# Rescheduled w2 quantisation pieces, Strassen weight sums split between GpSimd and VectorE, and a longer lag in the final combine/out-projection pipeline

A Trainium2 kernel in raw Bass for eight cores, reviewed for correctness before it was run.

## The reference

~~~python
import numpy as np
import jax
import jax.numpy as jnp
def _softmax(x, axis=-1):
    return jax.nn.softmax(x, axis=axis)
def _gelu(x):
    return jax.nn.gelu(x, approximate=True)
def _silu(x):
    return jax.nn.silu(x)
def _sigmoid(x):
    return jax.nn.sigmoid(x)
def _layernorm(x, axis=-1, eps=1e-5):
    m = jnp.mean(x, axis=axis, keepdims=True)
    v = jnp.var(x, axis=axis, keepdims=True)
    return (x - m) / jnp.sqrt(v + eps)
def _scatter_add(tgt, idx, src, axis=0):
    return tgt.at[idx].add(src)
def _segment_sum(src, seg, n):
    return jax.ops.segment_sum(src, seg, n)
kernel_name = 'mk_recurrent_d1_jaxref_2048_e0c6b1'
def setup_inputs(seed: int = 0):
    np.random.seed(seed)
    _w = jnp.asarray
    def _L0_attn_setup():
        import jax, jax.numpy as jnp
        import numpy as np
        D_STATE = 16
        DT_RANK = 6
        EPS = 1e-05
        def layer_norm(x, w, b):
            mu = jnp.mean(x, axis=-1, keepdims=True)
            var = jnp.mean((x - mu) ** 2, axis=-1, keepdims=True)
            return (x - mu) * jax.lax.rsqrt(var + EPS) * w + b
        def selective_scan(u, delta, A, Bp, Cp, Dp):
            delta_A = jnp.exp(jnp.einsum('bld,dn->bldn', delta, A))
            delta_B_u = jnp.einsum('bld,bln,bld->bldn', delta, Bp, u)
            Bsz, L, D = u.shape
            def step(x, inp):
                dA_t, dBu_t, C_t = inp
                x = dA_t * x + dBu_t
                y = jnp.einsum('bdn,bn->bd', x, C_t)
                return (x, y)
            x0 = jnp.zeros((Bsz, D, D_STATE), dtype=u.dtype)
            xs = (jnp.swapaxes(delta_A, 0, 1), jnp.swapaxes(delta_B_u, 0, 1), jnp.swapaxes(Cp, 0, 1))
            _, ys = jax.lax.scan(step, x0, xs)
            y = jnp.swapaxes(ys, 0, 1)
            return y + u * Dp
        def ssm(x, x_proj_W, dt_proj_W, dt_proj_b, A_log, D_param):
            A = -jnp.exp(A_log.astype(jnp.float32))
            dbc = x @ x_proj_W.T
            delta_r = dbc[..., :DT_RANK]
            Bp = dbc[..., DT_RANK:DT_RANK + D_STATE]
            Cp = dbc[..., DT_RANK + D_STATE:]
            delta = jax.nn.softplus(delta_r @ dt_proj_W.T + dt_proj_b) * 0.001
            return selective_scan(x, delta, A, Bp, Cp, D_param.astype(jnp.float32))
        key = jax.random.key(seed)
        ks = jax.random.split(key, 10)
        B, L, C, Din = (16, 2048, 2048, 96)
        A = jnp.tile(jnp.arange(1, D_STATE + 1, dtype=jnp.float32)[None, :], (Din, 1))
        return {'feat_patch': jax.random.normal(ks[0], (B, L, C), dtype=jnp.float32), 'ln_w': jnp.ones((C,), jnp.float32), 'ln_b': jnp.zeros((C,), jnp.float32), 'in_proj_W': jax.random.normal(ks[1], (Din, C), jnp.float32) * (1.0 / np.sqrt(C)), 'conv_w': jax.random.normal(ks[2], (Din, 1, 3), jnp.float32) * 0.3, 'conv_b': jnp.zeros((Din,), jnp.float32), 'x_proj_W': jax.random.normal(ks[3], (DT_RANK + 2 * D_STATE, Din), jnp.float32) * (1.0 / np.sqrt(Din)), 'dt_proj_W': jax.random.normal(ks[4], (Din, DT_RANK), jnp.float32) * (1.0 / np.sqrt(DT_RANK)), 'dt_proj_b': jnp.zeros((Din,), jnp.float32), 'A_log': jnp.log(A), 'D_param': jnp.ones((Din,), jnp.float32), 'out_proj_W': jax.random.normal(ks[5], (C, Din), jnp.float32) * (1.0 / np.sqrt(Din))}
    _L0_attn_in = _L0_attn_setup()
    def _L0_ffn_setup():
        import jax, jax.numpy as jnp
        import numpy as np
        EPS = 1e-05
        def act_quant(x):
            scale = 127.0 / jnp.clip(jnp.max(jnp.abs(x), axis=-1, keepdims=True), EPS)
            return jnp.clip(jnp.round(x * scale), -128.0, 127.0) / scale
        def weight_quant(w):
            scale = 1.0 / jnp.clip(jnp.mean(jnp.abs(w)), EPS)
            return jnp.clip(jnp.round(w * scale), -1.0, 1.0) / scale
        def bitlinear(x, w):
            return jnp.einsum('bsd,hd->bsh', act_quant(x), weight_quant(w))
        key = jax.random.key(seed)
        k0, k1, k2, k3 = jax.random.split(key, 4)
        d_model, hidden_dim = (2048, 5632)
        B, S = (4, 2048)
        x = jax.random.normal(k0, (B, S, d_model), dtype=jnp.float32)
        std = 0.02
        w1 = jax.random.normal(k1, (hidden_dim, d_model), dtype=jnp.float32) * std
        w2 = jax.random.normal(k2, (d_model, hidden_dim), dtype=jnp.float32) * std
        w3 = jax.random.normal(k3, (hidden_dim, d_model), dtype=jnp.float32) * std
        return {'x': x, 'w1': w1, 'w2': w2, 'w3': w3}
    _L0_ffn_in = _L0_ffn_setup()
    _d = {
        "L0_attn_feat_patch": _L0_attn_in["feat_patch"],
        "L0_attn_ln_w": _L0_attn_in["ln_w"],
        "L0_attn_ln_b": _L0_attn_in["ln_b"],
        "L0_attn_in_proj_W": _L0_attn_in["in_proj_W"],
        "L0_attn_conv_w": _L0_attn_in["conv_w"],
        "L0_attn_conv_b": _L0_attn_in["conv_b"],
        "L0_attn_x_proj_W": _L0_attn_in["x_proj_W"],
        "L0_attn_dt_proj_W": _L0_attn_in["dt_proj_W"],
        "L0_attn_dt_proj_b": _L0_attn_in["dt_proj_b"],
        "L0_attn_A_log": _L0_attn_in["A_log"],
        "L0_attn_D_param": _L0_attn_in["D_param"],
        "L0_attn_out_proj_W": _L0_attn_in["out_proj_W"],
        "L0_ffn_w1": _L0_ffn_in["w1"],
        "L0_ffn_w2": _L0_ffn_in["w2"],
        "L0_ffn_w3": _L0_ffn_in["w3"],
    }
    _x0 = _d["L0_attn_feat_patch"]
    _d["L0_attn_feat_patch"] = jax.random.normal(jax.random.fold_in(jax.random.key(seed), 1), (8, 2048, 2048), dtype=_x0.dtype)
    del _x0
    return _d
def reference(L0_attn_feat_patch, L0_attn_ln_w, L0_attn_ln_b, L0_attn_in_proj_W, L0_attn_conv_w, L0_attn_conv_b, L0_attn_x_proj_W, L0_attn_dt_proj_W, L0_attn_dt_proj_b, L0_attn_A_log, L0_attn_D_param, L0_attn_out_proj_W, L0_ffn_w1, L0_ffn_w2, L0_ffn_w3):
    def _L0_attn_ref(feat_patch, ln_w, ln_b, in_proj_W, conv_w, conv_b, x_proj_W, dt_proj_W, dt_proj_b, A_log, D_param, out_proj_W):
        import jax, jax.numpy as jnp
        import numpy as np
        D_STATE = 16
        DT_RANK = 6
        EPS = 1e-05
        def layer_norm(x, w, b):
            mu = jnp.mean(x, axis=-1, keepdims=True)
            var = jnp.mean((x - mu) ** 2, axis=-1, keepdims=True)
            return (x - mu) * jax.lax.rsqrt(var + EPS) * w + b
        def selective_scan(u, delta, A, Bp, Cp, Dp):
            delta_A = jnp.exp(jnp.einsum('bld,dn->bldn', delta, A))
            delta_B_u = jnp.einsum('bld,bln,bld->bldn', delta, Bp, u)
            Bsz, L, D = u.shape
            def step(x, inp):
                dA_t, dBu_t, C_t = inp
                x = dA_t * x + dBu_t
                y = jnp.einsum('bdn,bn->bd', x, C_t)
                return (x, y)
            x0 = jnp.zeros((Bsz, D, D_STATE), dtype=u.dtype)
            xs = (jnp.swapaxes(delta_A, 0, 1), jnp.swapaxes(delta_B_u, 0, 1), jnp.swapaxes(Cp, 0, 1))
            _, ys = jax.lax.scan(step, x0, xs)
            y = jnp.swapaxes(ys, 0, 1)
            return y + u * Dp
        def ssm(x, x_proj_W, dt_proj_W, dt_proj_b, A_log, D_param):
            A = -jnp.exp(A_log.astype(jnp.float32))
            dbc = x @ x_proj_W.T
            delta_r = dbc[..., :DT_RANK]
            Bp = dbc[..., DT_RANK:DT_RANK + D_STATE]
            Cp = dbc[..., DT_RANK + D_STATE:]
            delta = jax.nn.softplus(delta_r @ dt_proj_W.T + dt_proj_b) * 0.001
            return selective_scan(x, delta, A, Bp, Cp, D_param.astype(jnp.float32))
        residual = feat_patch
        x = layer_norm(feat_patch, ln_w, ln_b)
        x = x @ in_proj_W.T
        x_ncl = jnp.swapaxes(x, 1, 2)
        x_ncl = jax.lax.conv_general_dilated(x_ncl, conv_w, window_strides=(1,), padding=((1, 1),), dimension_numbers=('NCH', 'OIH', 'NCH'), feature_group_count=96)
        x_ncl = x_ncl + conv_b[None, :, None]
        x = jnp.swapaxes(x_ncl, 1, 2)
        x = jax.nn.silu(x)
        y = ssm(x, x_proj_W, dt_proj_W, dt_proj_b, A_log, D_param)
        out = y @ out_proj_W.T
        return out + residual
    def _L0_ffn_ref(x, w1, w2, w3):
        import jax, jax.numpy as jnp
        import numpy as np
        EPS = 1e-05
        def act_quant(x):
            scale = 127.0 / jnp.clip(jnp.max(jnp.abs(x), axis=-1, keepdims=True), EPS)
            return jnp.clip(jnp.round(x * scale), -128.0, 127.0) / scale
        def weight_quant(w):
            scale = 1.0 / jnp.clip(jnp.mean(jnp.abs(w)), EPS)
            return jnp.clip(jnp.round(w * scale), -1.0, 1.0) / scale
        def bitlinear(x, w):
            return jnp.einsum('bsd,hd->bsh', act_quant(x), weight_quant(w))
        h = jax.nn.silu(bitlinear(x, w1)) * bitlinear(x, w3)
        return bitlinear(h, w2)
    x = L0_attn_feat_patch
    xn = _layernorm(x, axis=-1)
    s = _L0_attn_ref(xn, L0_attn_ln_w, L0_attn_ln_b, L0_attn_in_proj_W, L0_attn_conv_w, L0_attn_conv_b, L0_attn_x_proj_W, L0_attn_dt_proj_W, L0_attn_dt_proj_b, L0_attn_A_log, L0_attn_D_param, L0_attn_out_proj_W)
    g = _silu(_L0_ffn_ref(xn, L0_ffn_w1, L0_ffn_w2, L0_ffn_w3))
    x = x + s * g
    return x
~~~

## The kernel before

This version passed the check below.

Parts that the change does not touch are left out, as marked.

~~~python
import numpy as np
from contextlib import ExitStack
import concourse.bass as bass
import concourse.mybir as mybir
from concourse.bass_utils import run_bass_kernel_spmd
F32 = mybir.dt.float32
BF16 = mybir.dt.bfloat16
I16 = mybir.dt.int16
F8 = mybir.dt.float8e4
F16 = mybir.dt.float16
AF = mybir.ActivationFunctionType
ALU = mybir.AluOpType
AXX = mybir.AxisListType.X
L = 2048
C = 2048
H = 5632
D = 96
NST = 16
RK = 6
EPS = 1e-5
NT = L // 128
NCC = C // 128
HB = 512
NHB = H // HB
NK2 = H // 128
EARLY = 5
WN = float(H * C)
NX = 5
NSTG = 4
HP = H // 4
HL = L // 2
NB = 6
NG = 8
UNITS = [("a", hb, t) for hb in range(EARLY) for t in range(NT)]
# ... lines 35 to 43 left out
NU = len(UNITS)
UI = {u: i for i, u in enumerate(UNITS)}
AORD = {u: i for i, u in enumerate([x for x in UNITS if x[0] == "a"])}
BORD = {u: i for i, u in enumerate([x for x in UNITS if x[0] == "b"])}
UB = [x for x in UNITS if x[0] == "b"]
NEARLY = EARLY * NT
REP = 8
# ... lines 51 to 58 left out
WBLK = [("1", hb) for hb in range(EARLY)] + [("3", hb) for hb in W3EARLY]
for _hb in range(EARLY, NHB):
    WBLK += [("1", _hb), ("3", _hb)]
WIDX = {b: i for i, b in enumerate(WBLK)}
def units_of(b):
    return [UI[("a" if b[0] == "1" else "b", b[1], t)] for t in range(NT)]
FIRST_U = {min(units_of(b)): b for b in WBLK}
END_U = {b: max(units_of(b)) for b in WBLK}
PRO = [[] for _ in range(NT)]
AFTER = [[] for _ in range(NU)]
PIECES = []
def _put(where, piece):
    PIECES.append(piece)
    where.append(len(PIECES) - 1)
_m1 = [("m", "1", b, q) for b in range(1, NHB) for q in range(4)]
for _t in range(1, NT - 1):
    for _ in range((_t * 33) // 14 - ((_t - 1) * 33) // 14):
        _put(PRO[_t], _m1.pop(0))
TAIL = []
for _k in "vvvmmmv":
# ... lines 79 to 81 left out
for _q in range(4):
    _put(D1, ("d", "1", 0, _q))
_m3 = [("m", "3", b, q) for b in range(NHB) if b != W3FIRST for q in range(4)]
_m3 += [("d", "3", W3FIRST, q) for q in range(4)]
_q1 = [("q", "1", hb, q) for hb in range(1, EARLY) for q in range(4)]
_free = [u for u in range(75) if not (u % 16 in (2, 5, 8, 11) and u < 64)]
_pick = {_free[(i * (len(_free) - 1)) // 43] for i in range(44)}
for _u in range(75):
    if _u % 16 in (2, 5, 8, 11) and _u < 64:
        _put(AFTER[_u], _q1.pop(0))
    elif _u in _pick:
        _put(AFTER[_u], _m3.pop(0))
U_SUM3 = 76
U_FIN3 = 77
U_QD3 = 77
D3 = [p for p in range(len(PIECES)) if PIECES[p][:2] == ("d", "3")]
_q3 = [("q", "3", hb, q) for hb in W3EARLY[1:] for q in range(4)]
_q3 += [("q", m, EARLY, q) for m in "13" for q in range(4)]
for _i in range(24):
    _put(AFTER[U2B + 1 + 3 * _i], _q3.pop(0))
assert not _q1 and not _q3 and not _m3
_m2 = [("m", "2", k, 0) for k in range(NK2)]
_q2 = [("q", "2", k, 0) for k in range(NK2)]
for _hb in range(EARLY, NHB):
    _q = [("q", m, _hb + 1, q) for m in "13" for q in range(4)] if _hb + 1 < NHB else []
    for _t in range(NT):
        _w = AFTER[UI[("b", _hb, _t)]]
        if _q and _t in (0, 1, 3, 4, 6, 7, 9, 10):
            _put(_w, _q.pop(0))
        if _hb < EARLY + 3:
            _n = 1 if _m2 and _t < 15 else 0
            for _ in range(_n):
                _put(_w, _m2.pop(0))
        elif _hb < NHB - 1:
            _n = 1 if _t >= 1 and len(_q2) > (30 if _hb == NHB - 3 else 15) else 0
            for _ in range(_n):
                _put(_w, _q2.pop(0))
        elif _t <= 7:
            for _ in range(2):
                if _q2:
                    _put(_w, _q2.pop(0))
    assert not _q
assert not _m2 and not _q2
U_SUM2 = UI[("b", EARLY + 2, NT - 1)]
U_TOT2 = U_SUM2 + 2
NP = len(PIECES)
PASS_DONE = {}
QORD = {}
MPASS = {}
_n = 0
for _t in range(NT):
    for _p in PRO[_t]:
        _n += 1
        PASS_DONE[_p] = _n
for _p in TAIL:
    if PIECES[_p][0] == "m":
        _n += 1
        PASS_DONE[_p] = _n
VSUM = {p: i for i, p in enumerate(p for p in TAIL if PIECES[p][0] == "v")}
_n += 2
MPASS["1"] = _n
for _p in D1:
    _n += 1
    PASS_DONE[_p] = _n
    QORD[_p] = len(QORD)
for _u in range(NU):
    for _p in AFTER[_u]:
        if PIECES[_p][0] == "d":
            continue
        _n += 1
        PASS_DONE[_p] = _n
        if PIECES[_p][0] == "q":
            QORD[_p] = len(QORD)
        else:
            MPASS[PIECES[_p][1]] = _n
    if _u == U_QD3:
        for _p in D3:
            _n += 1
            PASS_DONE[_p] = _n
            QORD[_p] = len(QORD)
PASS_END = _n
NQ = len(QORD)
QPIECE = {PIECES[p][1:]: p for p in QORD}
KH = NK2 // 2
QH = KH // 2
SPILL_P = {QPIECE[("2", k, 0)]: k for k in range(KH, NK2)}
SPILL_SLOT = {s: [p for p in SPILL_P if p % NSTG == s] for s in range(NSTG)}
N_RB = KH - 2
NP2 = NT // 2
NQD = 2 * NP2
P1, P6, P2, P7, P5, P3, P4 = range(1, 8)
W_U2, W_11, W_U3, W_U4, W_22, W_12, W_21 = range(1, 8)
LASTREAD = {P6: W_U2, P2: W_11, P7: W_U3, P5: W_22, P3: W_12, P4: W_21}
NM1 = 7 * NQD
NPS = 8
def m_read(m):
    return 7 * (m // 7) + LASTREAD[m % 7 + 1]
def pair_done(P):
    return 14 * (P + 1) if P < NP2 else NM1 + 8 * (P - NP2 + 1)
def h_tile(n):
    t = (n % (2 * NT)) // 2
    return t, (n // (2 * NT)) * KH * 128 + (n % 2) * HP
NHP = 4 * NT
U_SPL, U_DU, U_BC0 = 20, 26, 34
U_SC0, SCD = 84, 5
SCAN_AT = {U_SC0 + SCD * s: s for s in range(2 * NST)}
EXP_AT = {}
# ... lines 189 to 193 left out
def build_core_program():
    nc = bass.Bass("TRN2", target_bir_lowering=False)
    dr = {}
    def din(name, shp, dt=F32, kind="ExternalInput"):
        dr[name] = nc.dram_tensor(name, list(shp), dt, kind=kind).ap()
# ... lines 199 to 221 left out
    SB = lambda n, shp, dt=F32: es.enter_context(nc.sbuf_tensor(n, list(shp), dt))
    SEM = lambda n: es.enter_context(nc.semaphore(n))
# ... lines 224 to 256 left out
    WS = {"1": 0, "3": 1, "2": 2}
# ... lines 258 to 293 left out
    KB = 256
# ... lines 295 to 311 left out
    HT = [qx2[:, 12 * 1024:12 * 1024 + 2 * KH * 128], qx2[:, 24 * 1024:24 * 1024 + 2 * KH * 128]]
    S = lambda j: qx2[:, 18 * 1024 + j * QH * 128:18 * 1024 + (j + 1) * QH * 128]
# ... lines 314 to 321 left out
    def w2c(k):
        if k < KH:
            return at8[:, k * 2048:(k + 1) * 2048]
        i = k - KH
        if i < 8:
            return wq[:, i * 2048:(i + 1) * 2048]
# ... lines 328 to 333 left out
        return at8[:, 40 * 1024 + (i - N_RB) * 2048:40 * 1024 + (i - N_RB + 1) * 2048]
    B11 = lambda i: w2c(i)[:, 0:1024]
    B12 = lambda i: w2c(i)[:, 1024:2048]
    B21 = lambda i: w2c(QH + i)[:, 0:1024]
    B22 = lambda i: w2c(QH + i)[:, 1024:2048]
    xo = lambda t: at[:, (t % 2) * 2048:(t % 2 + 1) * 2048]
    pt = lambda t: at[:, 24 * KB + (t % 2) * 2048:24 * KB + (t % 2 + 1) * 2048]
    gg = lambda v: sh[:, (v % 3) * HB:(v % 3 + 1) * HB]
    rr = lambda v: sh[:, (3 + v % 3) * HB:(4 + v % 3) * HB]
    cs = lambda q, i: gs(4 * (q % 2) + i)
    E_21, E_22, E_12, E_11 = range(4)
    ps = [es.enter_context(nc.psum_tensor(f"ps{i}", [128, 512], F32)) for i in range(8)]
# ... lines 346 to 368 left out
    s_thr = SEM("s_thr")
    s_q2 = SEM("s_q2")
    s_w2s = [SEM(f"s_w2s{i}") for i in range(NSTG)]
    s_mm = SEM("s_mm")
    s_ea = SEM("s_ea")
    s_eb = SEM("s_eb")
# ... lines 375 to 378 left out
    s_u = SEM("s_u")
    s_pj = SEM("s_pj")
    s_pje = SEM("s_pje")
    s_bcs = SEM("s_bcs")
    s_sp = SEM("s_sp")
    s_du = SEM("s_du")
    s_ex = SEM("s_ex")
    s_bl = [SEM(f"s_bl{i}") for i in range(2)]
    s_cl = [SEM(f"s_cl{i}") for i in range(2)]
    s_bm = SEM("s_bm")
    s_sc = SEM("s_sc")
    s_yp = SEM("s_yp")
    s_ya = SEM("s_ya")
    s_hc = SEM("s_hc")
    s_ht = [SEM(f"s_ht{i}") for i in range(2)]
    s_tf = SEM("s_tf")
    s_sf = SEM("s_sf")
    s_op = SEM("s_op")
    s_w2l = SEM("s_w2l")
    s_w2x = SEM("s_w2x")
    s_mf = SEM("s_mf")
    s_dv = SEM("s_dv")
    s_ac = SEM("s_ac")
    s_pa = [SEM(f"s_pa{i}") for i in range(2)]
    s_pl = [SEM(f"s_pl{i}") for i in range(2)]
    s_cb = SEM("s_cb")
    s_po = SEM("s_po")
    s_g = SEM("s_g")
    s_ev = SEM("s_ev")
    s_xo = [SEM(f"s_xo{i}") for i in range(2)]
    s_o = [SEM(f"s_o{i}") for i in range(2)]
    NCST = 10
    def bank_wait(eng, i):
# ... lines 412 to 421 left out
    def _(sy):
        def first_x(t):
            sy.dma_start(out=xt(t), in_=dr["x"][t * 128:(t + 1) * 128, :]
                         ).then_inc(s_xf[t], 16)
        for t in range(NX):
            first_x(t)
        def slot_wait(o):
            if o in VSUM:
                sy.wait_ge(s_vs, VSUM[o] + 1)
            elif o in SPILL_P:
                sy.wait_ge(s_w2s[o % NSTG], 16 * (SPILL_SLOT[o % NSTG].index(o) + 1))
            elif o < NP:
                sy.wait_ge(s_pc, PASS_DONE[o])
            else:
                sy.wait_ge(s_pc, PASS_END + (o - NP) + 1)
        def load_piece(p):
            kind, m, b, q = PIECES[p]
            if p >= NSTG:
                slot_wait(p - NSTG)
            src = dr["w2T"][b] if m == "2" else wsrc[m][b, q]
            sy.dma_start(out=stg_s(p), in_=src).then_inc(s_stg[p % NSTG], 16)
        def load_h(n):
            t, col = h_tile(n)
            if n < 2:
                slot_wait(max(p for p in range(NP) if p % NSTG == n))
            else:
                sy.wait_ge(s_pc, PASS_END + n - 1)
            if n % 2 == 0:
                g = gslot_b(BORD[("b", EARLY if n < 2 * NT else NHB - 1, t)])
                sy.wait_ge(s_gs[g % NG], 16 * (nstore(g) + 1))
            sy.dma_start(out=hst_s(n), in_=dr["h_scr"][t * 128:(t + 1) * 128, col:col + HP]
                         ).then_inc(s_stg[n % 2], 16)
        def turn_h(n):
            P = n // 4
            sy.wait_ge(s_q2, NQ + n + 1)
            if n % 4 == 0 and P >= 2:
                sy.wait_ge(s_mf, pair_done(P - 2))
            if n < 4:
                sy.wait_ge(s_mm, UI[("b", NHB - 1, 8)] + 1)
            elif n < 8:
                sy.wait_ge(s_mm, UI[("b", NHB - 1, 14)] + 1)
            sy.dma_start_transpose(
                out=Ah(P, n // 2 % 2, n % 2).rearrange("p (a b) -> p a b", b=128),
                in_=i16_s(NQ + n)[:, 0:HP].bitcast(F16)
            ).then_inc(s_ht[n % 2], 16)
        def load_x(t):
            if t >= 2:
                sy.wait_ge(s_o[t % 2], 64 * (t // 2))
            sy.dma_start(out=xo(t), in_=dr["x"][t * 128:(t + 1) * 128, :]
                         ).then_inc(s_xo[t % 2], 16)
            for i in range(2):
                sy.wait_ge(s_pa[i], 64 * (t // 2 + 1))
            if t >= 2:
                sy.wait_ge(s_ev, 4 * (t - 2) + 4)
            sy.dma_start(out=pt(t), in_=dr["part_scr"][t * 128:(t + 1) * 128, :]
                         ).then_inc(s_pl[t % 2], 16)
        for t in range(NT):
            for p in PRO[t]:
                load_piece(p)
            if t == 0:
                sy.dma_start(out=inproj_sb, in_=dr["inprojT"][:]).then_inc(s_cst, 16)
                for src, dst in (("lnw", lnw_sb), ("lnb", lnb_sb),
                                 ("Alog", A_sb[:]), ("Dp", Dp_c),
                                 ("convw", sm[0:D, 0:3]), ("convb", convb_c),
                                 ("dtb", dtb_c), ("xprojT", xprojT_sb[:]),
                                 ("dtT", dtT_sb[2 * NST:2 * NST + RK, :])):
                    sy.dma_start(out=dst, in_=dr[src][:]).then_inc(s_cst, 16)
        for p in TAIL + D1:
            load_piece(p)
        for u in range(NU):
            for p in AFTER[u]:
                load_piece(p)
            kind, hb, t = UNITS[u]
            if kind == "b" and hb == NHB - 1 and t >= 9:
                n = t - 9
                if t == 9:
                    load_h(0)
                    load_h(1)
                turn_h(n)
                load_h(n + 2)
        for n in range(7, NHP):
            if n == 4 * (NP2 + 1):
                sy.wait_ge(s_mf, NM1)
                for i in range(KH - N_RB):
                    sy.dma_start(out=w2c(KH + N_RB + i), in_=dr["w2q_scr"][KH + N_RB + i]
                                 ).then_inc(s_w2x, 16)
                sy.dma_start(out=outproj_sb, in_=dr["outprojT"][:]).then_inc(s_op, 16)
                load_x(0)
            P = n // 4 - NP2 - 1
            if n % 4 == 0 and P >= 0:
                load_x(2 * P + 1)
            turn_h(n)
            if n + 2 < NHP:
                load_h(n + 2)
            if n % 4 == 3 and P >= 0:
                load_x(2 * P + 2)
        load_x(NT - 1)
        for i in range(2):
            sy.wait_ge(s_o[i], 64 * (NT // 2))
    @blk.gpsimd
    def _(g):
        g.memset(sm[:, 8:9], EPS)
        g.memset(sm[:, 9:10], EPS * EPS)
        g.memset(sm[0:D, 7:8], 1.0)
        iob = sh[:, 0:128]
        g.iota(iob, [[1, 128]], channel_multiplier=-1,
               allow_small_or_imprecise_dtypes=True)
        g.drain()
        g.tensor_single_scalar(ident, iob, 0.0, ALU.is_equal)
        g.drain()
        g.tensor_copy(identb, ident)
        g.memset(onesm[:], 1.0)
        g.drain()
        g.tensor_copy(th[:, 15:16], sm[:, 8:9]).then_inc(s_gset, 1)
        for t in range(NX, NT):
            g.wait_ge(s_zt, 4 * (t - NX) + 4)
            g.wait_ge(s_qi, t - NX + 1)
            g.dma_start(out=xt(t), in_=dr["x"][t * 128:(t + 1) * 128, :]
                        ).then_inc(s_x[t % NX], 16)
        def load_bc(s):
# ... lines 542 to 545 left out
            if s >= 2:
                g.wait_ge(s_yp, s - 1)
                g.wait_ge(s_ya, s - 1)
            g.dma_start(out=Bn(s), in_=dr["bc_scr"][:, n:n + 1, half(s)]
                        .to_broadcast([REP, D // REP, HL])).then_inc(s_bl[s % 2], 16)
            g.dma_start(out=Cn(s), in_=dr["bc_scr"][:, NST + n:NST + n + 1, half(s)]
                        .to_broadcast([REP, D // REP, HL])).then_inc(s_cl[s % 2], 16)
        def add_y(s):
# ... lines 554 to 556 left out
        for u in range(NU):
            kind, hb, t = UNITS[u]
            if u == 0:
                g.wait_ge(s_pje, 4)
                g.wait_ge(s_stg[D1[-1] % NSTG], 16 * (D1[-1] // NSTG + 1))
                for r in range(REP):
                    g.dma_start(out=dr["bc_scr"][r, 0:2 * NST], in_=bcd_sb[0:2 * NST, :]
                                ).then_inc(s_bcs, 16)
            if u == U_BC0:
# ... lines 566 to 568 left out
                g.wait_ge(s_bl[s % 2], 16 * (s // 2 + 1))
                g.tensor_tensor(Bn(s), Bn(s), du[:, half(s)], ALU.mult
                                ).then_inc(s_bm, 1)
                if s >= 1:
                    add_y(s - 1)
                if s + 1 < 2 * NST:
                    load_bc(s + 1)
            if u == U_SC0 + SCD * 2 * NST:
                add_y(2 * NST - 1)
            if u >= 2:
                for p in AFTER[u - 2]:
                    if p in SPILL_P:
                        g.wait_ge(s_q2, QORD[p] + 1)
                        g.dma_start(out=dr["w2q_scr"][SPILL_P[p]], in_=stg8(p)
                                    ).then_inc(s_w2s[p % NSTG], 16)
        g.wait_ge(s_mm, NU)
        for i in range(NSTG):
            g.wait_ge(s_w2s[i], 16 * len(SPILL_SLOT[i]))
        g.wait_ge(s_pc, PASS_END)
        for i in range(2):
            for w in range(4):
                g.dma_start(out=w2c(KH + 4 * i + w), in_=dr["w2q_scr"][KH + 4 * i + w]
                            ).then_inc(s_w2l, 16)
        def store_part(q, e, i, h):
            t, cb = 2 * (q // 2) + i, q % 2 + 2 * h
            g.dma_start(out=dr["part_scr"][t * 128:(t + 1) * 128, cb * 512:(cb + 1) * 512],
                        in_=cs(q, e)).then_inc(s_pa[q % 2], 16)
        for q in range(NQD):
            if 1 <= q <= 4:
                for i in range(8 + 3 * (q - 1), 8 + 3 * q):
                    g.dma_start(out=w2c(KH + i), in_=dr["w2q_scr"][KH + i]
                                ).then_inc(s_w2l, 16)
            g.wait_ge(s_dv, 7 * q + W_11)
            store_part(q, E_11, 0, 0)
            g.wait_ge(s_dv, 7 * q + W_22)
            store_part(q, E_22, 1, 1)
            g.wait_ge(s_dv, 7 * q + W_12)
            store_part(q, E_12, 0, 1)
            g.wait_ge(s_dv, 7 * q + W_21)
            store_part(q, E_21, 1, 0)
        for v in range(4 * NT):
            t, cb = v // 4, v % 4
            g.wait_ge(s_ev, v + 1)
            g.dma_start(out=dr["out"][t * 128:(t + 1) * 128, cb * 512:(cb + 1) * 512],
                        in_=xo(t)[:, cb * 512:(cb + 1) * 512]).then_inc(s_o[t % 2], 16)
    @blk.tensor
    def _(pe):
        def in_proj(t):
            g, o = t // 4, (t % 4) * 128
            pe.wait_ge(s_fold, 1)
            if t % 4 == 0 and g >= 2:
                pe.wait_ge(s_ipe, g - 1)
            pe.wait_ge(s_zev, 4 * t + 4)
            for c in range(NCC):
                ins = pe.matmul(ps[6 + g % 2][0:D, o:o + 128],
                                inproj_sb[:, c * D:(c + 1) * D], zT(t)[:, c, :],
                                start=(c == 0), stop=(c == NCC - 1))
            ins.then_inc(s_ip, 1)
        def turn_q(t):
            pe.wait_ge(s_qb, t + 1)
            for b in range(2):
# ... lines 630 to 684 left out
        for q in range(4):
            pe.wait_ge(s_q2, QORD[QPIECE[("1", 0, q)]] + 1)
            for u in range(NB):
                for c in range(4 * q, 4 * q + 4):
# ... lines 689 to 691 left out
                if q == 3:
                    ins.then_inc(s_mm, 1)
        for u in range(NB, NU):
            kind, hb, t = UNITS[u]
            m = "1" if kind == "a" else "3"
            bank_wait(pe, u)
            for c in range(NCC):
                if u in FIRST_U and c % 4 == 0:
                    pe.wait_ge(s_q2, QORD[QPIECE[(m, hb, c // 4)]] + 1)
                ins = pe.matmul(bank(u)[:], qx[:, t * C + c * 128:t * C + (c + 1) * 128],
                                wq_s((m, hb))[:, c * HB:(c + 1) * HB],
                                start=(c == 0), stop=(c == NCC - 1))
            ins.then_inc(s_mm, 1)
            if u == U_FIN3:
                mean_total(2, "3", 6)
# ... lines 707 to 710 left out
                pe.wait_ge(s_ac, m // 7 + 1)
            else:
                pe.wait_ge(s_dv, m_read(m))
        def product(q, i, lhs, rhs):
            m = 7 * q + i - 1
            if m >= NPS:
                wait_read(m - NPS)
            elif m < NB:
                bank_wait(pe, NU + (m - NU) % NB)
            for c in range(QH):
                ins = pe.matmul(ps[m % NPS][:], lhs[:, c * 128:(c + 1) * 128],
                                rhs(c)[:, (q % 2) * 512:(q % 2 + 1) * 512],
                                start=(c == 0), stop=(c == QH - 1))
            ins.then_inc(s_mf, 1)
        pe.wait_ge(s_q2, NQ)
        pe.wait_ge(s_tf, 4 * QH)
        for q in range(NQD):
            P = q // 2
            if q % 2 == 0:
                for i in range(2):
                    pe.wait_ge(s_ht[i], 16 * (2 * P + 2))
            product(q, P1, Ah(P, 0, 0), B11)
            pe.wait_ge(s_sf, 4 * P + 2)
            product(q, P6, S(1), T2)
            product(q, P2, Ah(P, 0, 1), B21)
            pe.wait_ge(s_sf, 4 * P + 3)
            product(q, P7, S(2), T3)
            product(q, P5, S(0), T1)
            pe.wait_ge(s_sf, 4 * P + 4)
            product(q, P3, S(3), B22)
            product(q, P4, Ah(P, 1, 1), T4)
        def out_proj(v):
            t, cb = v // 4, v % 4
            if v >= 2:
                pe.wait_ge(s_ev, v - 1)
            else:
                pe.wait_ge(s_dv, 7 * NQD)
            pe.matmul(ps[6 + v % 2][:], yb[:, t * 128:(t + 1) * 128],
                      outproj_sb[:, cb * 512:(cb + 1) * 512],
                      start=True, stop=True).then_inc(s_po, 1)
        pe.wait_ge(s_w2l, 16 * N_RB)
        for v in range(4 * NT):
            t, cb = v // 4, v % 4
            cols = slice(cb * 512, (cb + 1) * 512)
            if v >= NB:
                pe.wait_ge(s_cb, v - NB + 1)
            else:
                wait_read(NM1 - NPS + v)
            if t % 2 == 0 and cb == 0:
                for i in range(2):
                    pe.wait_ge(s_ht[i], 16 * (2 * (NP2 + t // 2) + 2))
            for k in range(KH):
                if v == 0 and k == N_RB:
                    pe.wait_ge(s_w2x, 16 * (KH - N_RB))
                lhs = Ah(NP2 + t // 2, t % 2, k // QH)
                c = k % QH
                ins = pe.matmul(bank(v)[:], lhs[:, c * 128:(c + 1) * 128],
                                w2c(KH + k)[:, cols], start=(k == 0), stop=(k == KH - 1))
            ins.then_inc(s_mf, 1)
            if v == 0:
                pe.wait_ge(s_op, 16)
            else:
                out_proj(v - 1)
        out_proj(4 * NT - 1)
    @blk.vector
    def _(v):
        def x_stats(t):
            b6 = bst[:, (t % 2) * 24:(t % 2 + 1) * 24]
            if t < NX:
                v.wait_ge(s_xf[t], 16)
            else:
                v.wait_ge(s_x[t % NX], 16 * (t // NX))
            for i in range(4):
                v.bn_stats(b6[:, 6 * i:6 * i + 6], xt(t)[:, i * 512:(i + 1) * 512])
            v.drain()
            v.bn_aggr(mv[:, 2 * t:2 * t + 2], b6).then_inc(s_st, 1)
        def x_head(t):
            c1 = slice(t, t + 1)
# ... lines 789 to 791 left out
            v.tensor_scalar(xt(t), xt(t), mv[:, 2 * t:2 * t + 1], r12c(t),
                            ALU.subtract, ALU.mult).then_inc(s_zn, 1)
            v.tensor_tensor(tc1[:, c1], stds[:, 2 * t + 1:2 * t + 2], r1c(t), ALU.mult)
            v.tensor_scalar(tc127[:, c1], stds[:, 2 * t + 1:2 * t + 2], r1c(t), 127.0,
# ... lines 796 to 815 left out
        for t in range(NT):
# ... lines 817 to 819 left out
            if t == 2:
# ... lines 821 to 823 left out
                v.tensor_tensor(ip3, ip3,
                                lnw_sb[:].unsqueeze(2).to_broadcast([128, NCC, D]),
                                ALU.mult).then_inc(s_fold, 1)
            if t % 4 == 2 and t > 4:
                ip_out(t // 4 - 1)
        def mean_sum(m):
# ... lines 830 to 849 left out
        def clip_piece(p):
            kind, m, b, q = PIECES[p]
            n = QORD[p]
            v.wait_ge(s_pc, PASS_DONE[p])
            if m == "2":
# ... lines 855 to 857 left out
            else:
                dst = wq_s((m, b))[:, q * 2048:(q + 1) * 2048]
                i = WIDX[(m, b)]
                if i >= 4:
                    v.wait_ge(s_mm, END_U[WBLK[i - 4]] + 1)
                else:
                    v.wait_ge(s_ip, NT)
            v.tensor_scalar(dst, i16_s(n), -1.0, 1.0, ALU.max, ALU.min, saturate=False
                            ).then_inc(s_q2, 1)
        def h_scale(t):
            c1 = slice(t, t + 1)
            mx = hst[:, t:t + 1]
            v.drain()
            v.tensor_reduce(mx, hmx[:, t * NHB:(t + 1) * NHB], AXX, ALU.max)
            v.drain()
            v.tensor_scalar(mx, mx, sx3[:, c1], EPS, ALU.mult, ALU.max)
            v.drain()
            v.reciprocal(hst[:, NT + t:NT + t + 1], mx)
            v.tensor_single_scalar(hsd[:, c1], mx, w2h_c, ALU.mult)
            v.drain()
            v.tensor_scalar(hsq[:, c1], hst[:, NT + t:NT + t + 1], sx3[:, c1], 127.0,
                            ALU.mult, ALU.mult).then_inc(s_hc, 1)
        def h_cast(n):
            v.wait_ge(s_pc, PASS_END + n + 1)
            pc = i16_s(NQ + n)[:, 0:HP]
            v.tensor_copy(pc.bitcast(F16), pc).then_inc(s_q2, 1)
        def w2_sum(n):
            f, i = n // QH, n % QH
            if i == 0:
                v.drain()
            if f == 0:
                v.tensor_tensor(T1(i), B12(i), B11(i), ALU.subtract, saturate=False).then_inc(s_tf, 1)
            elif f == 1:
                v.tensor_tensor(T2(i), B22(i), T1(i), ALU.subtract, saturate=False).then_inc(s_tf, 1)
            elif f == 2:
                v.tensor_tensor(T4(i), B21(i), T2(i), ALU.subtract, saturate=False).then_inc(s_tf, 1)
            else:
                v.tensor_tensor(T3(i), B22(i), B12(i), ALU.subtract, saturate=False).then_inc(s_tf, 1)
        def h_sum(P, j):
            if j == 0:
                for i in range(2):
                    v.wait_ge(s_ht[i], 16 * (2 * P + 2))
                v.tensor_tensor(S(0), Ah(P, 1, 0), Ah(P, 1, 1), ALU.add).then_inc(s_sf, 1)
            elif j == 1:
                v.tensor_tensor(S(1), S(0), Ah(P, 0, 0), ALU.subtract).then_inc(s_sf, 1)
            elif j == 2:
                v.tensor_tensor(S(2), Ah(P, 0, 0), Ah(P, 1, 0), ALU.subtract).then_inc(s_sf, 1)
            else:
                v.tensor_tensor(S(3), Ah(P, 0, 1), S(1), ALU.subtract).then_inc(s_sf, 1)
        def tail_sum(p):
            v.wait_ge(s_stg[p % NSTG], 16 * (p // NSTG + 1))
            v.tensor_reduce(mcol(p), stg_s(p), AXX, ALU.add, apply_absolute_value=True
                            ).then_inc(s_vs, 1)
# ... lines 911 to 948 left out
        for u in range(NU):
            kind, hb, t = UNITS[u]
            if kind == "b":
                k = BORD[UNITS[u]]
                v.wait_ge(s_mm, u + 1)
                g = gslot_b(k)
                if k < NG:
                    v.wait_ge(s_ea, AORD[("a", hb, t)] + 1)
                elif k < NEARLY:
                    v.wait_ge(s_al[g % NG], 16 * nload(g))
                else:
                    v.wait_ge(s_ea, k + 1)
                v.tensor_tensor(gs(g), bank(u)[:], gs(g), ALU.mult).then_inc(s_eb, 1)
                v.drain()
                v.tensor_reduce(hmx[:, t * NHB + hb:t * NHB + hb + 1], gs(g), AXX, ALU.max,
                                apply_absolute_value=True).then_inc(s_hm, 1)
                if hb == NHB - 1:
                    h_scale(t)
                    if 9 <= t < 15:
                        h_cast(t - 9)
                    for n in range(3 * t, min(3 * t + 3, 4 * QH)):
                        w2_sum(n)
                    if t == NT - 2:
                        v.wait_ge(s_mm, UI[("b", NHB - 1, 11)] + 1)
                        v.drain()
                        for j in range(4):
                            h_sum(0, j)
                            v.drain()
            if u >= 2:
                for p in AFTER[u - 2]:
                    if PIECES[p][0] == "q":
                        clip_piece(p)
                    elif PIECES[p][0] == "d":
                        dual_sum(p)
            if u == U_QD3 + 1:
                for p in D3:
                    clip_piece(p)
# ... lines 986 to 1013 left out
        for i in range(NG):
            v.wait_ge(s_gs[i], 16 * (len(range(i, NEARLY + NT * NHB, NG)) - 1))
        for q in range(NQD):
            P, e = q // 2, q % 2
            n0 = 4 * P + 6 + 2 * e
            b = lambda i: ps[(7 * q + i - 1) % NPS][:]
            def add(i, dst, x, y):
                v.drain()
                v.wait_ge(s_mf, 7 * q + i)
                v.tensor_tensor(dst, x, y, ALU.add).then_inc(s_dv, 1)
            if q >= 2:
                v.wait_ge(s_pa[e], 64 * (q // 2))
            u2, u3, u4 = cs(q, E_22), cs(q, E_21), cs(q, E_12)
            v.wait_ge(s_ac, q + 1)
# ... lines 1028 to 1035 left out
            if n0 + 1 < NHP:
                h_cast(n0 + 1)
            if e == 1 and P + 1 < NP2:
                for j in range(4):
                    v.drain()
                    h_sum(P + 1, j)
            add(P4, cs(q, E_21), b(P4), u3)
        def finish(w):
            t, cb = w // 4, w % 4
            cols = slice(cb * 512, (cb + 1) * 512)
            if cb == 0:
                v.wait_ge(s_xo[t % 2], 16 * (t // 2 + 1))
            v.tensor_scalar(rr(w), xo(t)[:, cols], mv[:, 2 * t:2 * t + 1], r1c(t),
                            ALU.subtract, ALU.mult)
            v.wait_ge(s_po, w + 1)
            v.drain()
            v.tensor_tensor(rr(w), ps[6 + w % 2][:], rr(w), ALU.add)
            v.drain()
            v.wait_ge(s_g, w + 1)
            v.tensor_tensor(rr(w), rr(w), gg(w), ALU.mult)
            v.drain()
            v.tensor_tensor(xo(t)[:, cols], rr(w), xo(t)[:, cols], ALU.add).then_inc(s_ev, 1)
        for i in range(2):
            v.wait_ge(s_pa[i], 64 * NP2)
        for w in range(4 * NT):
            t, cb = w // 4, w % 4
            cols = slice(cb * 512, (cb + 1) * 512)
            if cb == 0:
                v.wait_ge(s_pl[t % 2], 16 * (t // 2 + 1))
            v.wait_ge(s_mf, NM1 + w + 1)
            v.tensor_tensor(pt(t)[:, cols], bank(w)[:], pt(t)[:, cols], ALU.add
                            ).then_inc(s_cb, 1)
            if w >= 1:
                finish(w - 1)
            n = 4 * NP2 + 6 + w // 2
            if w % 2 == 1 and n < NHP:
                h_cast(n)
        finish(4 * NT - 1)
    @blk.scalar
    def _(sc):
        sc.preload_act_table_set("sqrt_and_others")
        sc.wait_ge(s_gset, 1)
        def x_roots(t):
            va = mv[:, 2 * t + 1:2 * t + 2]
            sc.wait_ge(s_st, t + 1)
            sc.activation(stds[:, 2 * t:2 * t + 1], va, AF.Sqrt, bias=eps_c)
            sc.activation(stds[:, 2 * t + 1:2 * t + 2], va, AF.Sqrt, scale=1.0 + EPS,
                          bias=eps2_c).then_inc(s_sq, 1)
        def z_out(t):
            for b in range(4):
                sc.wait_ge(s_zt, 4 * t + b + 1)
                if t >= 4 and b == 0:
                    sc.wait_ge(s_ip, t - 3)
                sc.activation(zT(t)[:, 4 * b:4 * b + 4, :],
# ... lines 1090 to 1099 left out
        def scale_piece(p):
            n = QORD[p]
            sc.wait_ge(s_stg[p % NSTG], 16 * (p // NSTG + 1))
            if n >= 2:
                sc.wait_ge(s_q2, n - 1)
            sc.activation(i16_s(n), stg_s(p), AF.Copy, scale=wscale(PIECES[p][1])
                          ).then_inc(s_pc, 1)
        def h_piece(n):
            t = h_tile(n)[0]
            sc.wait_ge(s_stg[n % 2], 16 * (len(range(n % 2, NP, NSTG)) + n // 2 + 1))
            if n % 2 == 0:
                sc.wait_ge(s_hc, t + 1)
            if n >= 2:
                sc.wait_ge(s_ht[n % 2], 16 * ((n - 2) // 2 + 1))
            else:
                sc.wait_ge(s_q2, NQ - 1 + n)
            sc.activation(i16_s(NQ + n)[:, 0:HP], hst_s(n), AF.Copy,
                          scale=hsq[:, t:t + 1]).then_inc(s_pc, 1)
        def load_gate(k):
            kind, hb, t = UB[k]
            g = gslot_b(k)
            sc.wait_ge(s_gs[g % NG], 16 * nstore(g))
            sc.dma_start(out=gs(g), in_=dr["a_scr"][hb, t]
                         ).then_inc(s_al[g % NG], 16)
        def store_h(k):
            kind, hb, t = UB[k]
            g = gslot_b(k)
            sc.wait_ge(s_hm, k + 1)
            sc.dma_start(out=dr["h_scr"][t * 128:(t + 1) * 128, hb * HB:(hb + 1) * HB],
                         in_=gs(g)).then_inc(s_gs[g % NG], 16)
        x_roots(0)
# ... lines 1131 to 1174 left out
        for u in range(NU):
# ... lines 1176 to 1180 left out
            if kind == "a":
                j = AORD[UNITS[u]]
                sc.wait_ge(s_mm, u + 1)
                g = gslot_a(j)
                if g >= NG:
# ... lines 1186 to 1226 left out
        for q in range(NQD):
            if q >= 2:
                sc.wait_ge(s_pa[q % 2], 64 * (q // 2))
            else:
                i = 4 * q + E_11
                sc.wait_ge(s_gs[i], 16 * (len(range(i, NEARLY + NT * NHB, NG)) - 1))
            sc.wait_ge(s_mf, 7 * q + P1)
            sc.activation(cs(q, E_11), ps[7 * q % NPS][:], AF.Copy).then_inc(s_ac, 1)
            for n in (4 * (q // 2) + 6 + 2 * (q % 2), 4 * (q // 2) + 7 + 2 * (q % 2)):
                if n < NHP:
                    h_piece(n)
        for i in range(2):
            sc.wait_ge(s_pa[i], 64 * NP2)
        for w in range(4 * NT):
            t, cb = w // 4, w % 4
            cols = slice(cb * 512, (cb + 1) * 512)
            sc.wait_ge(s_cb, w + 1)
            if w >= 3:
                sc.wait_ge(s_ev, w - 2)
            sc.activation(gg(w), pt(t)[:, cols], AF.Silu, scale=hsd[:, t:t + 1]
                          ).then_inc(s_g, 1)
# ... lines 1248 to 1253 left out
_PROG_CACHE = {}
# ... lines 1255 to 1294 left out
~~~

## The change

The change takes work off VectorE near the end of the FFN. More w2 quantise pieces are issued during hidden blocks 8 and 9, so the last block has few left. The weight sums T1 and T3 move to GpSimd, while VectorE keeps T2 and T4, with new semaphores `s_t1`, which VectorE waits for, and `s_t3`, which PE waits for. In the last phase the x and partial-sum loads move from the sync queue to GpSimd, and `out_proj` and `finish` run two column blocks behind the main matmul so that PE, ScalarE and VectorE overlap more.

~~~diff
--- before.py
+++ after.py
@@ -112,13 +112,13 @@
             _n = 1 if _m2 and _t < 15 else 0
             for _ in range(_n):
                 _put(_w, _m2.pop(0))
         elif _hb < NHB - 1:
-            _n = 1 if _t >= 1 and len(_q2) > (30 if _hb == NHB - 3 else 15) else 0
+            _n = 2 if _t in (4, 9, 14)[:_hb - EARLY - 2 + 1] else 1
             for _ in range(_n):
                 _put(_w, _q2.pop(0))
-        elif _t <= 7:
-            for _ in range(2):
+        elif _t <= 6:
+            for _ in range(2 if _t < 2 else 1):
                 if _q2:
                     _put(_w, _q2.pop(0))
     assert not _q
 assert not _m2 and not _q2
@@ -390,9 +390,11 @@
     s_yp = SEM("s_yp")
     s_ya = SEM("s_ya")
     s_hc = SEM("s_hc")
     s_ht = [SEM(f"s_ht{i}") for i in range(2)]
+    s_t1 = SEM("s_t1")
     s_tf = SEM("s_tf")
+    s_t3 = SEM("s_t3")
     s_sf = SEM("s_sf")
     s_op = SEM("s_op")
     s_w2l = SEM("s_w2l")
     s_w2x = SEM("s_w2x")
@@ -463,19 +465,8 @@
             sy.dma_start_transpose(
                 out=Ah(P, n // 2 % 2, n % 2).rearrange("p (a b) -> p a b", b=128),
                 in_=i16_s(NQ + n)[:, 0:HP].bitcast(F16)
             ).then_inc(s_ht[n % 2], 16)
-        def load_x(t):
-            if t >= 2:
-                sy.wait_ge(s_o[t % 2], 64 * (t // 2))
-            sy.dma_start(out=xo(t), in_=dr["x"][t * 128:(t + 1) * 128, :]
-                         ).then_inc(s_xo[t % 2], 16)
-            for i in range(2):
-                sy.wait_ge(s_pa[i], 64 * (t // 2 + 1))
-            if t >= 2:
-                sy.wait_ge(s_ev, 4 * (t - 2) + 4)
-            sy.dma_start(out=pt(t), in_=dr["part_scr"][t * 128:(t + 1) * 128, :]
-                         ).then_inc(s_pl[t % 2], 16)
         for t in range(NT):
             for p in PRO[t]:
                 load_piece(p)
             if t == 0:
@@ -505,18 +496,11 @@
                 for i in range(KH - N_RB):
                     sy.dma_start(out=w2c(KH + N_RB + i), in_=dr["w2q_scr"][KH + N_RB + i]
                                  ).then_inc(s_w2x, 16)
                 sy.dma_start(out=outproj_sb, in_=dr["outprojT"][:]).then_inc(s_op, 16)
-                load_x(0)
-            P = n // 4 - NP2 - 1
-            if n % 4 == 0 and P >= 0:
-                load_x(2 * P + 1)
             turn_h(n)
             if n + 2 < NHP:
                 load_h(n + 2)
-            if n % 4 == 3 and P >= 0:
-                load_x(2 * P + 2)
-        load_x(NT - 1)
         for i in range(2):
             sy.wait_ge(s_o[i], 64 * (NT // 2))
     @blk.gpsimd
     def _(g):
@@ -580,8 +564,22 @@
                     if p in SPILL_P:
                         g.wait_ge(s_q2, QORD[p] + 1)
                         g.dma_start(out=dr["w2q_scr"][SPILL_P[p]], in_=stg8(p)
                                     ).then_inc(s_w2s[p % NSTG], 16)
+            if kind == "b" and hb == NHB - 1 and t <= 10:
+                if t == 0:
+                    g.wait_ge(s_mm, END_U[("1", NHB - 2)] + 1)
+                    g.wait_ge(s_mm, END_U[("3", NHB - 2)] + 1)
+                    g.wait_ge(s_q2, QORD[QPIECE[("2", KH - 1, 0)]] + 1)
+                for n in (2 * t, 2 * t + 1):
+                    if n < QH:
+                        g.tensor_tensor(T1(n), B12(n), B11(n), ALU.subtract, saturate=False
+                                        ).then_inc(s_t1, 1)
+                    else:
+                        g.drain()
+                        i = n - QH
+                        g.tensor_tensor(T3(i), B22(i), B12(i), ALU.subtract, saturate=False
+                                        ).then_inc(s_t3, 1)
         g.wait_ge(s_mm, NU)
         for i in range(NSTG):
             g.wait_ge(s_w2s[i], 16 * len(SPILL_SLOT[i]))
         g.wait_ge(s_pc, PASS_END)
@@ -605,13 +603,27 @@
             g.wait_ge(s_dv, 7 * q + W_12)
             store_part(q, E_12, 0, 1)
             g.wait_ge(s_dv, 7 * q + W_21)
             store_part(q, E_21, 1, 0)
+        def load_x(t):
+            if t >= 2:
+                g.wait_ge(s_o[t % 2], 64 * (t // 2))
+            g.dma_start(out=pt(t), in_=dr["part_scr"][t * 128:(t + 1) * 128, :]
+                        ).then_inc(s_pl[t % 2], 16)
+            g.dma_start(out=xo(t), in_=dr["x"][t * 128:(t + 1) * 128, :]
+                        ).then_inc(s_xo[t % 2], 16)
+        g.wait_ge(s_mf, NM1)
+        for i in range(2):
+            g.wait_ge(s_pa[i], 64 * NP2)
+        load_x(0)
+        load_x(1)
         for v in range(4 * NT):
             t, cb = v // 4, v % 4
             g.wait_ge(s_ev, v + 1)
             g.dma_start(out=dr["out"][t * 128:(t + 1) * 128, cb * 512:(cb + 1) * 512],
                         in_=xo(t)[:, cb * 512:(cb + 1) * 512]).then_inc(s_o[t % 2], 16)
+            if cb == 3 and t + 2 < NT:
+                load_x(t + 2)
     @blk.tensor
     def _(pe):
         def in_proj(t):
             g, o = t // 4, (t % 4) * 128
@@ -722,9 +734,10 @@
                                 rhs(c)[:, (q % 2) * 512:(q % 2 + 1) * 512],
                                 start=(c == 0), stop=(c == QH - 1))
             ins.then_inc(s_mf, 1)
         pe.wait_ge(s_q2, NQ)
-        pe.wait_ge(s_tf, 4 * QH)
+        pe.wait_ge(s_tf, 2 * QH)
+        pe.wait_ge(s_t3, QH)
         for q in range(NQD):
             P = q // 2
             if q % 2 == 0:
                 for i in range(2):
@@ -766,12 +779,13 @@
                 c = k % QH
                 ins = pe.matmul(bank(v)[:], lhs[:, c * 128:(c + 1) * 128],
                                 w2c(KH + k)[:, cols], start=(k == 0), stop=(k == KH - 1))
             ins.then_inc(s_mf, 1)
-            if v == 0:
+            if v == 1:
                 pe.wait_ge(s_op, 16)
-            else:
-                out_proj(v - 1)
+            if v >= 2:
+                out_proj(v - 2)
+        out_proj(4 * NT - 2)
         out_proj(4 * NT - 1)
     @blk.vector
     def _(v):
         def x_stats(t):
@@ -882,18 +896,17 @@
             pc = i16_s(NQ + n)[:, 0:HP]
             v.tensor_copy(pc.bitcast(F16), pc).then_inc(s_q2, 1)
         def w2_sum(n):
             f, i = n // QH, n % QH
-            if i == 0:
-                v.drain()
             if f == 0:
-                v.tensor_tensor(T1(i), B12(i), B11(i), ALU.subtract, saturate=False).then_inc(s_tf, 1)
-            elif f == 1:
-                v.tensor_tensor(T2(i), B22(i), T1(i), ALU.subtract, saturate=False).then_inc(s_tf, 1)
-            elif f == 2:
-                v.tensor_tensor(T4(i), B21(i), T2(i), ALU.subtract, saturate=False).then_inc(s_tf, 1)
+                v.wait_ge(s_t1, i + 1)
+                v.tensor_tensor(T2(i), B22(i), T1(i), ALU.subtract, saturate=False
+                                ).then_inc(s_tf, 1)
             else:
-                v.tensor_tensor(T3(i), B22(i), B12(i), ALU.subtract, saturate=False).then_inc(s_tf, 1)
+                if i == 0:
+                    v.drain()
+                v.tensor_tensor(T4(i), B21(i), T2(i), ALU.subtract, saturate=False
+                                ).then_inc(s_tf, 1)
         def h_sum(P, j):
             if j == 0:
                 for i in range(2):
                     v.wait_ge(s_ht[i], 16 * (2 * P + 2))
@@ -965,10 +978,11 @@
                 if hb == NHB - 1:
                     h_scale(t)
                     if 9 <= t < 15:
                         h_cast(t - 9)
-                    for n in range(3 * t, min(3 * t + 3, 4 * QH)):
-                        w2_sum(n)
+                    for n in range(2 * t - 6, min(2 * t - 4, 2 * QH)):
+                        if n >= 0:
+                            w2_sum(n)
                     if t == NT - 2:
                         v.wait_ge(s_mm, UI[("b", NHB - 1, 11)] + 1)
                         v.drain()
                         for j in range(4):
@@ -1064,13 +1078,14 @@
                 v.wait_ge(s_pl[t % 2], 16 * (t // 2 + 1))
             v.wait_ge(s_mf, NM1 + w + 1)
             v.tensor_tensor(pt(t)[:, cols], bank(w)[:], pt(t)[:, cols], ALU.add
                             ).then_inc(s_cb, 1)
-            if w >= 1:
-                finish(w - 1)
+            if w >= 2:
+                finish(w - 2)
             n = 4 * NP2 + 6 + w // 2
             if w % 2 == 1 and n < NHP:
                 h_cast(n)
+        finish(4 * NT - 2)
         finish(4 * NT - 1)
     @blk.scalar
     def _(sc):
         sc.preload_act_table_set("sqrt_and_others")
~~~

## The check

The check is the build for the chip, then a run in the instruction-level simulator with its race detector on. The run must end, and the outputs must be finite and agree with the reference within bounds. The ways it can end:

A. it passes
B. a data race: two accesses to the same memory (SBUF, PSUM or DRAM) that nothing orders, a PSUM bank conflict among them
C. a semaphore race: a wait that different increments can meet, or an increment or clear that is not ordered with a wait and can change what the wait sees
D. deadlock or hang: instructions wait on each other for ever, whether the build finds the cycle, the simulator stops, or the run times out
E. NaN or inf turns up in an output or on the way
F. wrong values: finite, but they differ from the reference by more than the check allows
G. a read of memory that was never written or still holds another tile's data, or an access out of bounds
H. the build refuses the kernel: no space, an operand or instruction that the hardware rules do not allow, or a check of the builder such as low-precision accumulation
I. the chip stops the program with an error

## The review, before the run

**Piece counts (safe).** Block 8 now takes 16+2 = 18 pieces and block 9 takes 16+3 = 19. Block 10 takes 2+2+1+1+1 = 7. The total is 44, so `assert not _m2 and not _q2` holds.

**int16 staging against the new schedule (least trusted).**
- `scale_piece` waits `sc.wait_ge(s_q2, n - 1)`, so piece n needs piece n-2 already clipped.
- VectorE clips `AFTER[u - 2]` at iteration u, after the `kind == "b"` block. For late units that block first waits `v.wait_ge(s_ea, k + 1)`.
- Before the change, no unit in the late blocks held more than two "q" pieces: either one weight piece plus one w2 piece, or two w2 pieces. The second piece then depended only on an earlier unit.
- Now `_t in (4, 9, 14)` gives two w2 pieces, and t = 4 and 9 are also in `(0, 1, 3, 4, 6, 7, 9, 10)`. Units (b,8,4), (b,8,9), (b,9,4) and (b,9,9) therefore carry three.

Numbers for (b,8,4):
- 72 q-pieces precede block 8, so its t=0..3 take orders 72–78 and t=4 takes 79, 80 and 81.
- Piece 81 needs `s_q2` ≥ 80, which means piece 79 is clipped. That happens in VectorE's iteration for (b,8,5), if a and b units alternate.
- VectorE there first needs `s_ea` ≥ 8·16+5+1 = 134, the gate of (a,8,5).
- If ScalarE scales `AFTER[u]` inside iteration u, as the `PASS_DONE` loop suggests, it is still in (b,8,4) with 133 gates done. `s_q2` stands at 79.
- ScalarE then waits on VectorE and VectorE waits on ScalarE, a closed cycle.

The D3 burst of four pieces escapes this. It is clipped at `U_QD3 + 1`, an "a" unit, where VectorE waits for no gate. ScalarE's loop body and the late unit order are not shown. A one-unit lag in ScalarE after the gate work, or "a" units leading by two, would save it.

**First w2 scale.** The first w2 piece moves from (b,8,1) to (b,8,0), which is `U_TOT2` if units alternate. `scale_piece` has no wait of its own on the w2 mean, so safety depends on where the hidden wait stands. A race is possible here.

**T1/T3 on GpSimd.**
- `s_t1` and `s_t3` each reach 11 over t = 0..10, with n = 0..21.
- VectorE's `w2_sum` covers n = 0..21 over t = 3..13, so `s_tf` reaches 22. PE waits 22 and 11, which match.
- T2(i) waits `s_t1 >= i + 1`. T4 follows a drain at i = 0, after all of T2.
- B11, B12 and B22 are ready through the `s_q2` wait on piece ("2", KH-1).
- PE reads of blocks ("1",9) and ("3",9) are covered by the `s_mm` waits.
- `g.drain()` orders T1's reads of B12 before T3's writes. T3's address is hidden; GpSimd may now write it before (b,10,t) finishes, so that region must be free by the end of block 9.
- VectorE's `w2_sum` at tile t needs only GpSimd's iteration t-3, and spills precede T work in each iteration, so no cycle arises here.

**Loads on GpSimd.**
- `s_mf >= NM1` frees the at8 bytes under `xo` and `pt`. `s_pa` ≥ 64·8 covers all partial stores.
- `load_x(t+2)` follows `s_ev` ≥ 4t+4, so `finish` has read `xo`, and ScalarE has read `pt` (through `s_g`).
- `s_o` ≥ 64·((t+2)//2) equals every store of that parity issued so far. This is the full-count rule of the Trainium skill's "DMA: Bandwidth & Descriptors" page.

**Lag of two (safe).**
- `out_proj(v-2)` waits for `finish(v-4)`, which runs in VectorE trip v-2.
- `finish(w-2)` needs `out_proj(w-2)`, issued at PE trip w.
- `gg` has three slots, and ScalarE's `s_ev >= w - 2` is met in trip w-1.
- Banks 6 and 7 are freed by `s_ev >= v - 1`.
- Transposes still lead PE: n = 39 is cast at w = 3 and needed at v = 8.

**Numerics.** T values stay within ±4, exact in fp8. The algebra is unchanged.

The "Debugging Trainium Hangs" skill page lists an unsatisfiable set of semaphore waits as a cause of hangs; the three-piece units fit that.

A 31%, B 11%, C 1%, D 47%, E 1%, F 4%, G 2%, H 2%, I 1%
Forecast: D.

## The result

The version deadlocked.

~~~text
DeadlockException: Deadlock detected!
simulate(): machine quiescent with 5 timeline(s) still parked — deadlock:
  core 0 I-1194: parked on SemWait { wait: SyncWait { sync_type: semaphore, id: 134, ant_name: Some("s_q2"), wait_mode: sem_ge_imm, wait_value: Some(107), wait_reg: None }, receive_overhead_ns: 8 }
  core 0 I-13283: parked on SemWait { wait: SyncWait { sync_type: semaphore, id: 140, ant_name: Some("s_ea"), wait_mode: sem_ge_imm, wait_value: Some(134), wait_reg: None }, receive_overhead_ns: 11 }
  core 0 I-16905: parked on SemWait { wait: SyncWait { sync_type: semaphore, id: 134, ant_name: Some("s_q2"), wait_mode: sem_ge_imm, wait_value: Some(80), wait_reg: None }, receive_overhead_ns: 4 }
  core 0 I-474: parked on SemWait { wait: SyncWait { sync_type: semaphore, id: 129, ant_name: Some("s_pc"), wait_mode: sem_ge_imm, wait_value: Some(204), wait_reg: None }, receive_overhead_ns: 0 }
  core 0 I-7260: parked on SemWait { wait: SyncWait { sync_type: semaphore, id: 140, ant_name: Some("s_ea"), wait_mode: sem_ge_imm, wait_value: Some(134), wait_reg: None }, receive_overhead_ns: 12 }
  Core 0: DVE waits for ACT, ACT waits for DVE.
  Core 0: DVE is stuck at I-13283 (EventSemaphore, just before kernel.py:974): s_ea (Sem140) is 133 and must be >= 134. ACT I-16909 (Activation, kernel.py:1202) would add 1, but comes 4 instructions after I-16905, where ACT is stuck; 42 more instructions would add to it.
  Core 0: ACT is stuck at I-16905 (EventSemaphore, just before kernel.py:1120): s_q2 (Sem134) is 79 and must be >= 80. DVE I-13289 (TensorScalarPtr, kernel.py:879) would add 1, but comes 6 instructions after I-13283, where DVE is stuck; 116 more instructions would add to it.
  Core 0: SP is stuck at I-474 (EventSemaphore, just before kernel.py:444): s_pc (Sem129) is 203 and must be >= 204. ACT I-16906 (Activation, kernel.py:1120) would add 1, but comes 1 instruction after I-16905, where ACT is stuck; 114 more instructions would add to it.
  Core 0: PE is stuck at I-7260 (EventSemaphore, just before kernel.py:713): s_ea (Sem140) is 133 and must be >= 134. ACT I-16909 (Activation, kernel.py:1202) would add 1, but comes 4 instructions after I-16905, where ACT is stuck; 42 more instructions would add to it.
  Core 0: PL is stuck at I-1194 (EventSemaphore, just before kernel.py:566): s_q2 (Sem134) is 79 and must be >= 107. DVE I-13289 (TensorScalarPtr, kernel.py:879) would add 1, but comes 6 instructions after I-13283, where DVE is stuck; 116 more instructions would add to it.
~~~

## The repair

A later version passed the same check. Against the failing version:

~~~diff
--- before.py
+++ after.py
@@ -107,19 +107,19 @@
     for _t in range(NT):
         _w = AFTER[UI[("b", _hb, _t)]]
         if _q and _t in (0, 1, 3, 4, 6, 7, 9, 10):
             _put(_w, _q.pop(0))
         if _hb < EARLY + 3:
             _n = 1 if _m2 and _t < 15 else 0
             for _ in range(_n):
                 _put(_w, _m2.pop(0))
         elif _hb < NHB - 1:
-            _n = 2 if _t in (4, 9, 14)[:_hb - EARLY - 2 + 1] else 1
+            _n = 2 if _t in ((5, 11) if _hb == NHB - 3 else (5, 11)) else 1
             for _ in range(_n):
                 _put(_w, _q2.pop(0))
         elif _t <= 6:
             for _ in range(2 if _t < 2 else 1):
                 if _q2:
                     _put(_w, _q2.pop(0))
     assert not _q
 assert not _m2 and not _q2
 U_SUM2 = UI[("b", EARLY + 2, NT - 1)]
~~~

## Why

**The fault.** It lies in `_n = 2 if _t in (4, 9, 14)[:_hb - EARLY - 2 + 1] else 1`. A few lines above, `if _q and _t in (0, 1, 3, 4, 6, 7, 9, 10):` has already put one weight piece on tiles 4 and 9. Units (b,8,4), (b,8,9), (b,9,4) and (b,9,9) therefore carry three "q" pieces each. In the version before, no unit of blocks 5 to 10 carried more than two.

Three is one too many because of `sc.wait_ge(s_q2, n - 1)` in `scale_piece`. ScalarE may scale piece n only once piece n-2 has been clipped. With three pieces on one unit, the third waits for the clip of the first on that same unit.

**The numbers.**
- Before block 8 there are 4 (`D1`) + 16 (`_q1`) + 4 (`D3`) + 24 (`_q3`) + 24 (blocks 5 to 7) = 72 pieces.
- Block 8 takes 72–73 at t=0, 74–75 at t=1, 76 at t=2, 77–78 at t=3, and 79, 80, 81 at t=4.
- Piece 81 needs `s_q2` ≥ 80, and the tool reports ACT parked on 80 with the value at 79.
- `s_pc` agrees. The counting loop gives piece 81 `PASS_DONE` 204, and the tool shows `s_pc` at 203.

**The cycle, in code order.**
- On ACT, the wait for `s_q2` ≥ 80 (I-16905) stands before the activation that raises `s_ea` to 134 (I-16909, four instructions later).
- On DVE, the wait `v.wait_ge(s_ea, k + 1)` for 134 (I-13283) stands before the clip that raises `s_q2` to 80 (I-13289, six instructions later). 134 means k = 133 = 8·16+5, which is tile 5 of block 8. The clip follows because `for p in AFTER[u - 2]:` comes after the gate work in the same iteration.
- Each engine holds, behind its own wait, the increment the other needs.

The other three are held up by these two. PE waits for the same `s_ea` 134 through `bank_wait`. SP waits for `s_pc` 204. GpSimd has run ahead to `s_q2` 107, which is the first spilled piece (k = 22, order 106).

**The repair.** One line changes: the doubled tiles become 5 and 11. Neither is in the weight-piece list, so those units carry two w2 pieces and no unit in these blocks exceeds two. The second piece of a unit then waits only for the last piece of an earlier one.

At t=5, that earlier piece is clipped in the DVE iteration gated by `s_ea` 134, and, by the order the tool shows at t=4, ACT reaches the pieces of t=5 after that gate. This removes the dependency itself, so it cures the fault and does not merely quiet the check.

Blocks 8 and 9 now take 18 + 18, which leaves 8 for block 10, where there is room for 9. The asserts still hold. The two branches of the repaired expression are identical, so its `if` has no effect.

Everything else in the change stays as it was in the version that passed: the T1/T3 sums on GpSimd, `s_t1` and `s_t3`, the moved `load_x`, and the lag of two. None of it caused this hang.

**Not settled.** ScalarE's loop body and the full order of `UNITS` are left out. The order of the two ACT instructions rests on the tool's message. Whether the other three triple units would also hang was not run.

## On a chip

It would hang on a chip too: both engines run their instructions in order, and neither wait can be met. This rests on the semaphore order in the code and in the tool's message and on the Trainium skill's "Debugging Trainium Hangs" page, which names an unsatisfiable set of semaphore waits as a cause of hangs; no chip run is shown.

## The review in hindsight

The review named the cause and the letter. The deciding step was to lay the new tile list against the weight-piece list ("t = 4 and 9 are also in `(0, 1, 3, 4, 6, 7, 9, 10)`") and then number the pieces. Its figures of 134 for the gate and `s_q2` at 79 against 80 match the tool's message exactly, and its piece orders 79, 80 and 81 agree with them.

It rightly left two links conditional: whether ScalarE scales a unit's pieces before the next gate, and the order of the late units. The tool's instruction order settled both at the point of the hang.

One suspicion did not bear out. The review raised a possible race on the w2 mean because the first w2 piece moves to (b,8,0). The repaired version keeps a piece at that place and passed.

## What to carry to other kernels

When work items are moved between slots of a schedule, count the items per slot against the depth of the buffer they pass through. For a producer that waits for item n-2, a third item in one slot makes it wait for an item of the same slot. If the consumer frees that item only after a gate which the producer opens later, the two engines deadlock. Check a new slot list against every other list that fills the same slots; totals that add up and asserts that hold do not show the overlap.
